# A change to a kernel

A Trainium2 kernel in raw Bass. Each change is traced through the code before it is run; then its result is given, and at the end why.

## The inputs

From the reference program:

~~~python
kernel_name = 'mk_metaformer_d1_conv_nchw256_r2_97c587'
~~~

The reference program's inputs, by name, type and shape:

~~~text
x: float32 [8, 128, 32, 32]
L0_conv_wq: float32 [256, 128, 1, 1]
L0_conv_wk: float32 [256, 128, 3, 3]
L0_conv_wv: float32 [256, 128, 3, 3]
L0_conv_mix: float32 [8, 8]
L0_conv_wo: float32 [256, 256, 1, 1]
L0_conv_bo: float32 [256]
L0_ffn_Wr: float32 [128, 8]
L0_ffn_br: float32 [8]
L0_ffn_ln_g: float32 [8, 128]
L0_ffn_ln_b: float32 [8, 128]
L0_ffn_W1: float32 [8, 128, 512]
L0_ffn_b1: float32 [8, 512]
L0_ffn_W2: float32 [8, 512, 128]
L0_ffn_b2: float32 [8, 128]
~~~

## The kernel

This version passes the check below. Parts that the changes do not touch are left out, as marked.

~~~python
import numpy as np
import concourse.bass as bass
from concourse import mybir
from contextlib import ExitStack
B, C, IMG = 8, 128, 32
TOK = IMG * IMG
HEADS, DH = 8, 32
INNER = HEADS * DH
TAPS = 9
HALFW = IMG // 2
WINO = (1, 2, 0, 3)
EXP, HID = 8, 512
SCALE = DH ** -0.5
P = 128
NB = 512
QC = 4
QT = TOK // QC
KC = TOK // P
UNITS = HEADS * QC
MROW = 3 * DH
VW = INNER + 2
# ... lines 22 to 34 left out
def wait(eng, sem, count):
    if isinstance(count, int) and count <= 0:
        return
    eng.wait_ge(sem, count)
def build(nc, x, wq, wk, wv, mix, wo, bo, wr, br, ln_g, ln_b, w1, b1, w2, b2,
# ... lines 40 to 53 left out
    with ctx:
        attn = ExitStack()
        def sem(name):
            return ctx.enter_context(nc.semaphore(name))
        def keep(name, shape, dt):
            return ctx.enter_context(nc.sbuf_tensor(name, shape, dt))
        def a_sb(name, shape, dt):
            return attn.enter_context(nc.sbuf_tensor(name, shape, dt))
        def under(name, shape):
            with ExitStack() as early:
                return early.enter_context(nc.sbuf_tensor(name, shape, f32))
        PV = [ctx.enter_context(nc.psum_tensor(f"PV{i}", [P, NB], f32)) for i in range(2)]
# ... lines 66 to 104 left out
        wch = a_sb("wch", [P, 2, 3, 4, INNER], f32r)
        wcl = a_sb("wcl", [P, 2, 3, 4, INNER], f32r)
# ... lines 107 to 115 left out
        wqh = a_sb("wqh", [P, INNER], f32r)
        wql = a_sb("wql", [P, INNER], f32r)
# ... lines 118 to 120 left out
        vh = a_sb("vh", [P, KC, VW], f32r)
        raw3 = under("raw3", [P, KC, INNER])
        vl = a_sb("vl", [P, KC, INNER], f32r)
        raw12 = under("raw12", [P, 2, 2 * KC * QT])
        raw1, raw2 = raw12[:, 0, :], raw12[:, 1, :]
        Eh = a_sb("Eh", [P, 2, KC, QT], f32r)
        El = a_sb("El", [P, 2, KC, QT], f32r)
# ... lines 128 to 130 left out
        acc = a_sb("acc", [P, KC, INNER], f32)
# ... lines 132 to 134 left out
        tmp = a_sb("tmp", [P, 2, INNER], f32)
# ... lines 136 to 144 left out
        raw_o = [raw2[:, RAWC + 2 * C + oc * INNER:RAWC + 2 * C + (oc + 1) * INNER] for oc in range(2)]
# ... lines 146 to 154 left out
        oh = Eh[:, 1, 0:4, :].rearrange("p a b -> p (a b)").rearrange("p (c t) -> p c t", c=2)
        ol = El[:, 1, 0:4, :].rearrange("p a b -> p (a b)").rearrange("p (c t) -> p c t", c=2)
        oh2 = Eh[:, 0, 0:4, :].rearrange("p a b -> p (a b)").rearrange("p (c t) -> p c t", c=2)
        ol2 = El[:, 0, 0:4, :].rearrange("p a b -> p (a b)").rearrange("p (c t) -> p c t", c=2)
# ... lines 159 to 194 left out
        Y, YT = PV[0][:, :], PV[1][:, :]
# ... lines 196 to 225 left out
        s_cv = sem("s_cv")
# ... lines 227 to 230 left out
        s_rlo = sem("s_rlo")
        s_stk = [sem(f"s_stk{i}") for i in range(2)]
        s_vhi = sem("s_vhi")
        s_vlo = sem("s_vlo")
# ... lines 235 to 454 left out
        def _(pool):
# ... lines 456 to 466 left out
            nc.gpsimd.memset(f(vh[:, :, INNER:VW]), 1.0).then_inc(s_const, 1)
# ... lines 468 to 499 left out
            def rotate(b, g):
                a, s = rot_a[g % 2], rot_s[g % 2]
                wait(pool, s_rf, b * 8 + g + 1)
                nc.gpsimd.tensor_tensor(s, s, table(sin_sb, g), ALU.mult).then_inc(s_rot, 1)
                wait(pool, s_rot, b * 8 + g + 1)
                nc.gpsimd.tensor_tensor(a, a, s, ALU.add).then_inc(s_rr, 1)
# ... lines 506 to 519 left out
            def pair(n0, prev=None, part=None, b=None):
                for k in range(2 * QC):
# ... lines 522 to 531 left out
                    if b is not None and k == 5:
                        mix_input(b + 1)
            def batch(b):
                for g in range(8):
                    rotate(b, g)
                if first(b):
                    with pool.Fori(0, HEADS // 2 - 1) as hp:
                        pair(b * UNITS + hp * 8)
                else:
                    for hp in range(HEADS // 2 - 1):
                        pair(b * UNITS + hp * 8, b - 1, hp)
                pair(b * UNITS + UNITS - 8, b=b)
# ... lines 544 to 548 left out
            wait(pool, s_pv, 2 * UNITS * B)
# ... lines 550 to 598 left out
        def _(pe):
            def mm(o, w, m, start, stop):
                return nc.tensor.matmul(o, w, m, start=start, stop=stop)
            def split3(o, wh, wl, mh, ml, start, stop):
                mm(o, wh, ml, start, False)
                mm(o, wl, mh, False, False)
                return mm(o, wh, mh, False, stop)
# ... lines 606 to 615 left out
            def prepare(n, k):
                if not isinstance(n, int) or n > 0:
                    pe.wait_ge(s_red, n * 2 * UNITS + 2 * k - 13)
# ... lines 619 to 622 left out
                if k in (2, 3):
                    mm(MX[:, 0:NB], mean_w[:, :], xt[:, (k - 2) * NB:(k - 1) * NB], True, True).then_inc(s_mean, 1)
                if k == 4:
                    wait(pe, s_sq, n + 1)
                    for j in range(KC):
                        last = mm(MX[:, 2 * j:2 * j + 2], ln_s[:, j * P:(j + 1) * P], mean_c[:, :], True, True)
                    last.then_inc(s_var, 1)
                if k in (5, 6):
# ... lines 631 to 635 left out
                    for j in range(KC // 2):
                        last = mm(MX[:, j * P:(j + 1) * P], rs[:, 1, 4 * i + j:4 * i + j + 1].to_broadcast([P, P]),
# ... lines 638 to 646 left out
            def conv_q(b, g):
                c, hf = g // 2, g % 2
                if g == 0:
                    pe.wait_ge(s_xin, b + 1)
                m = [t[:, hf * NB:(hf + 1) * NB] for t in (xh, xl)]
                split3(conv_bank(g), wqh[:, c * P:(c + 1) * P], wql[:, c * P:(c + 1) * P], m[0], m[1],
                       True, True).then_inc(s_cv, 1)
            def conv(b, cg, i):
                comp, kind, cols = WINO[i], cg // 2, slice(cg % 2 * P, (cg % 2 + 1) * P)
                if cg == 0:
                    if i == 0:
                        pe.wait_ge(s_uin, 2 * b + 2)
                    pe.wait_ge(s_rf, b * 8 + i + 1)
                elif i == 0:
                    pe.wait_ge(s_mc, b * 4 + cg)
                elif i == 1:
                    pe.wait_ge(s_ms, b * 4 + cg)
                else:
                    pe.wait_ge(s_eo, b * 8 + 2 * cg + i - 3)
                o = conv_bank(i)
                if kind == 0:
                    inner, edge = slice(0, NB - HALFW), slice(HALFW, NB)
                    wh, wl = (t[:, 0, :, comp, cols] for t in (wch, wcl))
                    mh, ml = (t[:, comp, HALFW:HALFW + NB] for t in (uh, ul))
                    mm(o, wh[:, 1, :], ml, True, False)
                    mm(o, wl[:, 1, :], mh, False, False)
                    split3(o[:, edge], wh[:, 0, :], wl[:, 0, :], mh[:, inner], ml[:, inner], False, False)
                    split3(o[:, inner], wh[:, 2, :], wl[:, 2, :], mh[:, edge], ml[:, edge], False, False)
                    mm(o, wh[:, 1, :], mh, False, True).then_inc(s_cv, 1)
                else:
                    for half in range(2):
                        oh_ = o[:, half * INNER:(half + 1) * INNER]
                        for dy in range(3):
                            at = (2 * (cg - 2) + half) * P + dy * HALFW
                            last = split3(oh_, uh[:, comp, at:at + P], ul[:, comp, at:at + P],
                                          wch[:, 1, dy, comp, :], wcl[:, 1, dy, comp, :], dy == 0, dy == 2)
                    last.then_inc(s_cv, 1)
            def out_transpose(n, hf):
                if hf == 0:
                    wait(pe, s_acc, (n + 1) * 2 * UNITS + 2)
                for c in range(2):
                    if hf == 1:
                        wait(pe, s_olo, n * 4 + c + 1)
                    for j in range(4):
                        last = nc.tensor.transpose(PV[c][:, j * P:(j + 1) * P],
                                                   acc[:, 4 * hf + j, c * P:(c + 1) * P], ident[:, :])
                    last.then_inc(s_tr, 1)
            def out_project(n, hf):
                wait(pe, s_olo, n * 4 + 2 * hf + 2)
                if hf == 1 and not apart(n, hf):
                    wait(pe, s_gate, n * 2 + 1)
                hi, lo = out_split(n, hf)
                for o in range(2):
                    for c in range(2):
                        cols = slice(o * P, (o + 1) * P)
                        last = split3(out_bank(n, hf)[:, o * NB:(o + 1) * NB], woh[:, c, cols], wol[:, c, cols],
                                      hi[:, c, :], lo[:, c, :], c == 0, c == 1)
                last.then_inc(s_wo, 1)
            def route_in(n):
                wait(pe, s_gate, n * 2 + 2)
                for j in range(KC):
                    last = nc.tensor.transpose(MX[:, j * P:(j + 1) * P], xg[:, j * P:(j + 1) * P], ident[:, :])
                last.then_inc(s_rx, 1)
                for j in range(KC):
                    last = mm(PV[0][:, j * EXP:(j + 1) * EXP], xg[:, j * P:(j + 1) * P], wr_c[:, :], True, True)
                last.then_inc(s_rt, 1)
            def prefix(n, red=None):
                wait(pe, s_mk, n + 1)
                if red is None:
                    wait(pe, s_xr, n + 1)
                else:
                    wait(pe, s_red, red)
                mm(MX[:, 0:MW], tri[:, :], mask[:, :], True, False)
                for i in range(1, KC + 1):
                    last = mm(MX[:, i * EXP:MW], ones_sq[:, :], mask[:, 0:MW - i * EXP], False, i == KC)
                last.then_inc(s_px, 1)
            def max_scores(n, k, p, head=None):
                st, q, _ = par_of(k)
                if p == 0:
                    wait(pe, s_mrow, n)
                    if q == 0:
                        wait(pe, s_stk[st], head)
                else:
                    wait(pe, s_red, 2 * n + 1)
                for i in range(2):
                    last = mm(MX[:, i * NB:(i + 1) * NB], qst[st][0:MROW, q * QT + p * P:q * QT + (p + 1) * P],
                              kst[st][0:MROW, i * NB:(i + 1) * NB], True, True)
                last.then_inc(s_mx, 1)
            def max_row(n, k):
                wait(pe, s_red, 2 * n + 2)
                for p in range(2):
                    last = mm(MX[0:1, p * P:(p + 1) * P], mcol[:, k % 2, p:p + 1], negid[:, :], True, True)
                last.then_inc(s_mt, 1)
            def scores(n, k, p, first=None):
                st, q, _ = par_of(k)
                if p == 0:
                    wait(pe, s_mrow, n + 1)
                wait(pe, s_ex, 2 * n + p - 1)
                if first is not None and p == 0:
                    pe.wait_ge(s_ms, first * 4 + 4)
                if first is not None and p == 1:
                    pe.wait_ge(s_eo, first * 8 + 8)
                for j in range(4):
                    jc = 4 * p + j
# ... lines 751 to 780 stand in the diff
                            if 1 <= k <= 5:
                                prepare(b + 1, k + 1)
                        if route is not None and k == 1 and p == 1:
                            prefix(route, 2 * n + 5)
                        values(n, k, p, range(2, 4))
                        if not (last and k == 7):
                            scores(n + 1, k + 1, p)
                        if not (last and k >= 6):
                            if last and p == 1:
                                prepared(b + 1, k + 1)
                            if route is not None and k == 1 and p == 1:
                                wait(pe, s_pr, route + 2)
                            max_scores(n + 2, k + 2, p, head)
                        values(n, k, p, range(4, KC))
            def batch(b):
                prev = None if first(b) else b - 1
# ... lines 797 to 813 stand in the diff
                conv(b, 1, 2)
                if prev is not None:
# ... lines 816 to 839 stand in the diff
                    return [None, b * 384 + hp * 96 + 96, b * 384 + hp * 96 + 192]
                if prev is None:
                    with pe.Fori(0, HEADS // 2 - 1) as hp:
                        pair(n + hp * 8, heads_next(hp), split=b * 4 + 4)
                else:
                    for hp in range(HEADS // 2 - 1):
                        pair(n + hp * 8, heads_next(hp), split=b * 4 + 4, route=prev if hp == 1 else None)
                pair(n + UNITS - 8, [None, b * 384 + 384, None], True, b)
            pe.wait_ge(s_const, 7)
            pe.wait_ge(s_trir, 1)
            pe.wait_ge(s_ones, 2)
            pe.wait_ge(s_negid, 1)
            prepare(0, 2)
            prepare(0, 3)
            prepare(0, 4)
            pe.wait_ge(s_wload, 16 * 8)
            weights(range(0, 3))
            prepare(0, 5)
            prepare(0, 6)
            weights(range(3, len(setup)))
            pe.wait_ge(s_tload, 16 * 5)
            mm(PV[0][:, 0:HEADS * HEADS], ones_row[:, :], mix_row[:, :], True, True).then_inc(s_mixp, 1)
            pe.wait_ge(t_vec, 16 * 7)
            for i in range(3):
                nc.tensor.transpose(PV[1][:, i * EXP:(i + 1) * EXP], vec_row[:, i, :], ident[0:EXP, 0:EXP])
            nc.tensor.transpose(PV[1][:, 32:64], b1_row[:, :], ident[0:EXP * HK, 0:EXP * HK])
            mm(PV[1][:, 64:64 + EXP], ones_row[:, :], br_row[:, :], True, True)
            mm(PV[1][:, 96:96 + EXP], mean_w[:, :], wr_sb[:, :], True, True)
            mm(PV[1][:, 80:80 + EXP], ones_row[:, :], rank_row[:, :], True, True).then_inc(t_col, 1)
            pe.wait_ge(s_wTlo, len(setup))
            batch(0)
            for b in range(1, B):
                batch(b)
            def bias_through(experts):
                for e in experts:
                    for k in range(HK):
                        c = e * HK + k
                        last = mm(ST[1][:, c:c + 1], w1raw[:, e, k * P:(k + 1) * P], vec_col[:, 1, e:e + 1], True, True)
                last.then_inc(t_lnb, 1)
            def x_transpose(j):
                wait(pe, t_x[j % XR], 16 * (j // XR + 1))
                wait(pe, t_xnl, j - 1)
                for i in range(4):
                    last = nc.tensor.transpose(XT[j % 2][:, i * P:(i + 1) * P], xrow[j % XR][:, i, 0:C], ident[:, :])
                last.then_inc(t_xt, 1)
            def hidden(j):
                w = wt[0][j % 2]
                wait(pe, t_w[0][j % 2], 16 * (j // 2 + 1))
                wait(pe, t_xnl, j + 1)
                for k in range(HK):
                    wait(pe, t_gl, 4 * j - 3 + k)
                    split3(H[k], w[:, k * P:(k + 1) * P], w[:, HID + k * P:HID + (k + 1) * P],
                           xnh[j % 2][:, :], xnl[j % 2][:, :], True, True).then_inc(t_h, 1)
            def y_transpose(j):
                wait(pe, t_ye, j + 1)
                wait(pe, t_yw, j)
                for i in range(4):
                    last = nc.tensor.transpose(YT[:, i * P:(i + 1) * P], yev[j % 2][:, i * P:(i + 1) * P], ident[:, :])
                last.then_inc(t_yt, 1)
            def project(j):
                w = wt[1][j % 2]
                wait(pe, t_w[1][j % 2], 16 * (j // 2 + 1))
                wait(pe, t_ye, j)
# ... lines 903 to 908 left out
            def combine(t):
                wait(pe, t_c[t % 4], 32 * (t // 4 + 1))
                wait(pe, t_ob, t - 1)
                for i in range(4):
                    o = XT[t % 2][:, i * P:(i + 1) * P]
                    mm(o, y12[t % 4][0][:, i, :], ident[:, :], True, False)
                    last = mm(o, y12[t % 4][1][:, i, :], ident[:, :], False, True)
                last.then_inc(t_cs, 1)
            out_transpose(B - 1, 0)
            pe.wait_ge(t_load, 32)
            bias_through(range(0, 2))
            out_transpose(B - 1, 1)
# ... lines 921 to 943 left out
        def _(act):
# ... lines 945 to 950 left out
            def weights(gs):
                for g in gs:
                    hi, _, srcs = setup[g]
                    act.wait_ge(s_wT, g + 1)
                    copy(hi, conv_bank(g)[:, 0:len(srcs) * P].rearrange("p (a o) -> p a o", o=P)).then_inc(s_wThi, 1)
# ... lines 956 to 964 left out
            def middle_copy(b, cg):
                act.wait_ge(s_cv, b * 20 + 4 * cg + 5)
                if cg in (1, 2):
                    act.wait_ge(s_rf, b * 8 + 2 * cg + 4)
                if cg == 3:
                    act.wait_ge(s_vlo, b * 4 + 2)
                copy(vt[1][:, :], conv_bank(0)).then_inc(s_mc, 1)
            def middle_half():
                act.wait_ge(s_wload, 16 * 8)
                for i in range(4):
                    g = raw_c[i // 2][i % 2].rearrange("o (c y x) -> o y x c", y=3, x=3)
                    copy(middle[i], g[:, :, 1, :], scale=0.5).then_inc(s_wb, 1)
            def rot_hi(b, g):
                wait(act, s_rr, b * 8 + g + 1)
                wait(act, s_sd[g % 2], b * 64 + 16 * (g // 2))
                copy(rt[:, g % 2, 0, :].bitcast(f32r), rot_a[g % 2]).then_inc(s_rhi, 1)
            def out_hi(n, hf):
                for c in range(2):
                    wait(act, s_tr, n * 4 + 2 * hf + c + 1)
                    if hf == 1 and not apart(n, hf):
                        wait(act, s_wo, n * 2 + 1)
                    copy(out_split(n, hf)[0][:, c, :], PV[c][:, :]).then_inc(s_ohi, 1)
            def gate_tanh(n, hf):
                wait(act, s_wo, n * 2 + hf + 1)
                if hf == 1:
                    wait(act, s_gate, n * 2 + 1)
                copy(eg[:, :], out_bank(n, hf)[:, NB:2 * NB], ACT.Tanh, bias=hbo[:, 0:1], scale=0.5).then_inc(s_eg, 1)
            def v_hi(b, g):
                cp, odd = g // 2, g % 2
                at = 4 * odd + 2 * cp
                act.wait_ge(s_eo, b * 8 + 5 + g)
                copy(vh[:, at:at + 2, 0:INNER], vt[odd][:, :].rearrange("p (j o) -> p j o", o=INNER)).then_inc(s_vhi, 1)
            def row_copy(n, k):
                st, q, _ = par_of(k)
                wait(act, s_mt, n + 1)
                copy(qst[st][MROW:MROW + 1, q * QT:(q + 1) * QT], MX[0:1, 0:QT]).then_inc(s_mrow, 1)
            def exps(n, k, p):
                wait(act, s_st, 2 * n + p + 1)
                copy(Eh[:, k % 2, 4 * p:4 * p + 4, :].rearrange("p a b -> p (a b)"), ST[p][:, :], ACT.Exp, scale=SCALE)
                wait(act, s_lo, 2 * n + p - 1)
                copy(E32[:, p, :], ST[p][:, :], ACT.Exp, scale=SCALE).then_inc(s_ex, 1)
            def row_transposed(n):
                wait(act, s_rx, n + 1)
                wait(act, s_xt, 16 * n + 32)
                wait(act, s_fill, 16 * (NROWS // FILL))
                copy(xr[0][:, :, 0:C], MX[:, :].rearrange("p (a c) -> p a c", c=C)).then_inc(s_xr, 1)
            def row_norm(n, g):
                wait(act, s_fac, n + 1)
                copy(xr[0][:, g, 0:C], xr[0][:, g, 0:C], ACT.Identity, bias=shift[:, g:g + 1],
                     scale=ny[:, KC + g:KC + g + 1]).then_inc(s_nx, 1)
            def second_exp(n):
                wait(act, s_rd, n + 1)
                copy(r_e[:, :], r_d[:, :], ACT.Exp).then_inc(s_re, 1)
            def pair(n0, last=False, b=None, route=None):
                for k in range(2 * QC):
                    if not (last and k == 7):
                        row_copy(n0 + k + 1, k + 1)
                        for p in range(2):
                            exps(n0 + k + 1, k + 1, p)
                        if last and k == 2:
                            square(b + 1)
                        if last and k == 6:
                            input_hi(b + 1)
                    else:
                        mixed_hi(b + 1, 0)
                        mixed_hi(b + 1, 1)
                    if route is not None:
                        if k == 0:
                            second_exp(route)
                        if k in (1, 2):
                            for g in range(4 * k - 4, 4 * k):
                                row_norm(route, g)
            def batch(b):
# ... lines 1038 to 1066 stand in the diff
                v_hi(b, 3)
                act.wait_ge(s_rlo, b * 8 + 8)
                exps(b * UNITS, 0, 1)
                if prev is None:
                    with act.Fori(0, HEADS // 2 - 1) as hp:
                        pair(b * UNITS + hp * 8)
                else:
                    for hp in range(HEADS // 2 - 1):
                        pair(b * UNITS + hp * 8, route=prev if hp == 1 else None)
                pair(b * UNITS + UNITS - 8, True, b)
            square(0)
            middle_half()
            weights(range(0, 6))
            input_hi(0)
            mixed_hi(0, 0)
            mixed_hi(0, 1)
            weights(range(6, len(setup)))
            act.wait_ge(s_mix, 2)
            act.wait_ge(t_colv, 1)
            batch(0)
            for b in range(1, B):
                batch(b)
            def weights_hi(experts):
                for e in experts:
                    copy(w1h[:, e, :], w1raw[:, e, :], scale=vec_col[:, 0, e:e + 1]).then_inc(t_whi, 1)
                    copy(w2h[:, e, :],
                         w2raw[:, e, :, :].rearrange("p k d -> p (k d)")).then_inc(t_whi, 1)
            def input_split(j):
                wait(act, t_xt, j + 1)
                if j >= 2:
                    wait(act, t_h, 4 * j - 4)
                copy(xnh[j % 2][:, :], XT[j % 2]).then_inc(t_xnh, 1)
            def gelus(j):
                i = j % 2
                for k in range(HK):
                    wait(act, t_h, 4 * j + k + 1)
                    if k == 0:
                        wait(act, t_hl, 2 * j - 2)
                        wait(act, t_y, j - 1)
                    copy(h32[:, i, k, :], H[k], ACT.Gelu, bias=f(wt[0][i][:, 2 * HID + k:2 * HID + k + 1])).then_inc(t_gl, 1)
                    if k == 2:
                        wait(act, t_gl, 4 * j + 2)
                        copy(hh[:, i, 0:2, :].rearrange("p a b -> p (a b)"),
                             h32[:, i, 0:2, :].rearrange("p a b -> p (a b)")).then_inc(t_hh, 1)
            def y_out(j):
                wait(act, t_y, j + 1)
                wait(act, t_yt, j - 1)
                copy(yev[j % 2][:, :], Y, ACT.Identity, bias=f(wt[1][j % 2][:, 2 * HID:2 * HID + 1])).then_inc(t_ye, 1)
            out_hi(B - 1, 0)
            act.wait_ge(t_load, 32)
            act.wait_ge(s_pv, 2 * UNITS * B)
            act.wait_ge(s_uin, 2 * B + 2)
            weights_hi(range(0, 1))
            out_hi(B - 1, 1)
            weights_hi(range(1, 3))
            gate_tanh(B - 1, 0)
            weights_hi(range(3, 6))
            gate_tanh(B - 1, 1)
            row_transposed(B - 1)
            weights_hi(range(6, EXP))
            second_exp(B - 1)
            for g in range(KC):
                row_norm(B - 1, g)
# ... lines 1130 to 1139 left out
        def _(dve):
# ... lines 1141 to 1143 left out
            def weights(gs):
                for g in gs:
                    hi, lo, srcs = setup[g]
                    dve.wait_ge(s_wThi, g + 1)
                    tt(lo, conv_bank(g)[:, 0:len(srcs) * P].rearrange("p (a o) -> p a o", o=P), f(hi),
# ... lines 1149 to 1189 left out
            def rotate(b, g):
                hf, bank = g % 2, conv_bank(g)
                wait(dve, s_cv, b * 20 + g + 1)
                if g >= 2:
                    wait(dve, s_rlo, b * 8 + g - 1)
                tt(rot_a[hf], bank, table(cos_sb, g), ALU.mult)
                nc.vector.stream_shuffle(rot_s[hf], bank, swap).then_inc(s_rf, 1)
# ... lines 1197 to 1201 left out
            def even_odd(b, cg, odd):
                dve.wait_ge(s_cv, b * 20 + 4 * cg + 7 + odd)
                dve.wait_ge(s_ms, b * 4 + cg + 1)
                if odd == 0:
                    tt(vt[0][:, :], conv_bank(2), vt[0][:, :], ALU.add).then_inc(s_eo, 1)
                else:
                    tt(vt[1][:, :], vt[1][:, :], conv_bank(3), ALU.subtract).then_inc(s_eo, 1)
            def turn(b, g):
                cg, odd = g // 2 - 2, g % 2
                dve.wait_ge(s_rlo, b * 8 + g - 1)
                dve.wait_ge(s_eo, b * 8 + 2 * cg + odd + 1)
                tt(rot_a[odd], vt[odd][:, :], table(cos_sb, g), ALU.mult)
                nc.vector.stream_shuffle(rot_s[odd], vt[odd][:, :], swap).then_inc(s_rf, 1)
            def rot_lo(b, g):
                wait(dve, s_rhi, b * 8 + g + 1)
                tt(rt[:, g % 2, 1, :].bitcast(f32r), rot_a[g % 2], rt[:, g % 2, 0, :], ALU.subtract).then_inc(s_rlo, 1)
            def out_lo(n, hf):
                hi, lo = out_split(n, hf)
                for c in range(2):
                    wait(dve, s_ohi, n * 4 + 2 * hf + c + 1)
                    tt(lo[:, c, :], PV[c][:, :], f(hi[:, c, :]), ALU.subtract).then_inc(s_olo, 1)
            def gate(n, hf):
                cols = slice(hf * NB, (hf + 1) * NB)
                base = n * 4 + hf * 2
                wait(dve, s_eg, n * 2 + hf + 1)
                ts(eg[:, :], eg[:, :], 1.0, 0.5, ALU.add, ALU.mult).then_inc(s_gch, 1)
                wait(dve, s_gch, base + 1)
                stt(eg[:, :], out_bank(n, hf)[:, 0:NB], bo_sb[:, 0:1], eg[:, :], ALU.add, ALU.mult).then_inc(s_gch, 1)
                wait(dve, s_gch, base + 2)
                wait(dve, s_xg, n * 16 + 16)
                tt(xg[:, cols], xg[:, cols], eg[:, :], ALU.add).then_inc(s_gate, 1)
            def v_lo(b, g):
                cp, odd = g // 2, g % 2
                at = (slice(None), slice(4 * odd + 2 * cp, 4 * odd + 2 * cp + 2), slice(0, INNER))
                wait(dve, s_vhi, b * 4 + g + 1)
                tt(vl[at], vt[odd][:, :].rearrange("p (j o) -> p j o", o=INNER), f(vh[at]), ALU.subtract).then_inc(s_vlo, 1)
            def take_max(n, k, p):
                wait(dve, s_mx, 2 * n + p + 1)
                nc.vector.tensor_reduce(mcol[:, k % 2, p:p + 1], MX[:, :], AX, ALU.max).then_inc(s_red, 1)
            def exp_lo(n, k, p):
                wait(dve, s_ex, 2 * n + p + 1)
                at = (slice(None), k % 2, slice(4 * p, 4 * p + 4), slice(None))
                tt(El[at].rearrange("p a b -> p (a b)"), E32[:, p, :], f(Eh[at]).rearrange("p a b -> p (a b)"),
                   ALU.subtract).then_inc(s_lo, 1)
            def normalise(n, k, p, head):
                wait(dve, s_pv, 2 * n + p + 1)
                nc.vector.reciprocal(rl[:, p:p + 1], PV[p][:, INNER:INNER + 1]).then_inc(s_rl, 1)
# ... lines 1249 to 1251 left out
                stt(tmp[:, p, :].rearrange("p (g d) -> p g d", d=DH), PV[p][:, 0:INNER].rearrange("p (g d) -> p g d", d=DH),
# ... lines 1253 to 1258 left out
            def clear(n):
                wait(dve, s_tr, n * 4 + 4)
                nc.vector.memset(acc[:, :, :], 0.0)
            def logits(n):
                wait(dve, s_rt, n + 1)
                nc.vector.tensor_copy(lg[:, :, :].rearrange("p a e -> p (a e)"), PV[0][:, 0:KC * EXP]).then_inc(s_lg, 1)
# ... lines 1265 to 1327 left out
                    tt(r_c[all3], r_c[all3], each(rank_sb[:, :]), ALU.mult).then_inc(s_rk, 1)
                if s == 31:
                    wait(dve, s_rk, base + 40)
                    nc.vector.tensor_reduce(r_m[:, 3, :], r_c[all3], AX, ALU.max).then_inc(s_rk, 1)
                if s == 32:
                    wait(dve, s_rk, base + 41)
                    tt(r_o2[all3], r_c[all3], over(r_m[:, 3, :]), ALU.is_equal).then_inc(s_rk, 1)
                if s == 33:
                    wait(dve, s_rk, base + 42)
                    tt(mask[:, 0:KC * EXP].rearrange("p (a e) -> p a e", e=EXP), r_o1[all3], r_o2[all3], ALU.add).then_inc(s_mk, 1)
                if s == 37:
                    wait(dve, s_px, n + 1)
                    wait(dve, s_pr, n + 1)
                    tt(r_sl[all3], MX[:, 0:KC * EXP].rearrange("p (a e) -> p a e", e=EXP), each(run[:, :]), ALU.add).then_inc(s_rk, 1)
                    wait(dve, s_rk, base + 43)
                    tt(run[:, :], run[:, :], MX[:, KC * EXP:MW], ALU.add).then_inc(s_pr, 1)
                if s == 38:
                    wait(dve, s_re, n + 1)
                    ts(r_s[:, :], r_e[:, :], 1.0, None, ALU.add).then_inc(s_rk, 1)
                if s == 39:
                    wait(dve, s_rk, base + 44)
                    nc.vector.reciprocal(xr[0][:, :, C + 1], r_s[:, :]).then_inc(s_rk, 1)
                if s == 40:
                    wait(dve, s_rk, base + 45)
                    tt(xr[1][:, :, C + 1], r_e[:, :], xr[0][:, :, C + 1], ALU.mult).then_inc(s_rk, 1)
                    nc.vector.tensor_copy(xr[0][:, :, C], code[:, 0, :]).then_inc(s_rk, 1)
                    nc.vector.tensor_copy(xr[1][:, :, C], code[:, 1, :]).then_inc(s_rk, 1)
                if s == 41:
                    wait(dve, s_rk, base + 48)
                    ts(code[:, :, :], code[:, :, :], float(-TOK), None, ALU.add).then_inc(s_rk, 1)
                    tt(r_c[all3], r_o1[all3], r_sl[all3], ALU.mult).then_inc(s_rk, 1)
                if s == 42:
                    wait(dve, s_rk, base + 50)
                    nc.vector.tensor_reduce(slotf[:, 0, :], r_c[all3], AX, ALU.add).then_inc(s_rk, 1)
                    tt(r_l2[all3], r_o2[all3], r_sl[all3], ALU.mult).then_inc(s_rk, 1)
                if s == 43:
                    wait(dve, s_rk, base + 52)
                    nc.vector.tensor_reduce(slotf[:, 1, :], r_l2[all3], AX, ALU.add).then_inc(s_rk, 1)
                if s == 44:
                    wait(dve, s_rk, base + 53)
                    nc.vector.tensor_copy(slot[:, :], slotf[:, :, :].rearrange("p c a -> p (c a)")).then_inc(s_slot, 1)
            def pair(n0, h0, last=False, b=None, prev=None, slots=None):
                for k in range(2 * QC):
                    n, head = n0 + k, h0 + k // QC
                    for p in range(2):
                        if not (last and k >= 6):
                            take_max(n + 2, k + 2, p)
                        if last and k == 6 and p == 0:
                            prepare(b + 1, 7)
                        if last and k == 7:
                            if p == 0:
                                input_lo(b + 1)
                            mixed_lo(b + 1, p)
                        normalise(n, k, p, head)
                        if slots is not None:
                            route(prev, slots + 4 * k + 2 * p)
                        if not (last and k == 7):
                            exp_lo(n + 1, k + 1, p)
                        if slots is not None:
                            route(prev, slots + 4 * k + 2 * p + 1)
                        if last and 1 <= k <= 5 and p == 0:
                            prepare(b + 1, k + 1)
            def batch(b):
# ... lines 1391 to 1401 stand in the diff
                rotate(b, 3)
                middle_sums(b, 0)
                even_odd(b, 0, 0)
                rot_lo(b, 2)
# ... lines 1406 to 1444 stand in the diff
                        pair(n + hp * 8, hp * 2)
                else:
                    for hp in range(HEADS // 2 - 1):
                        pair(n + hp * 8, hp * 2, prev=prev, slots=32 * hp if hp < 2 else None)
                pair(n + UNITS - 8, HEADS - 2, True, b)
            prepare(0, 2)
            prepare(0, 3)
            prepare(0, 4)
            mix_weights(0)
            mix_weights(1)
            weights(range(0, 2))
            prepare(0, 5)
            prepare(0, 6)
            mix_weights(2)
            mix_weights(3)
            dve.wait_ge(s_tload, 16 * 5)
            prepare(0, 7)
            weights(range(2, 6))
            input_lo(0)
            mixed_lo(0, 0)
            mixed_lo(0, 1)
            weights(range(6, len(setup)))
            dve.wait_ge(s_mixp, 1)
            nc.vector.tensor_copy(mix_sb[:, :], PV[0][:, 0:HEADS * HEADS]).then_inc(s_mix, 1)
            ts(hbo[:, :], bo_sb[:, 1:2], 0.5, None, ALU.mult).then_inc(s_mix, 1)
            dve.wait_ge(s_xin, 1)
            nc.vector.memset(acc[:, :, :], 0.0).then_inc(s_nrm, 2)
            dve.wait_ge(t_col, 1)
            nc.vector.tensor_copy(vec_col[:, :, :].rearrange("p a e -> p (a e)"), PV[1][:, 0:3 * EXP])
            nc.vector.tensor_copy(br_sb[:, :], PV[1][:, 64:64 + EXP])
            dve.wait_ge(s_tri, 3)
            nc.vector.tensor_copy(run[:, :], ebase[:, :]).then_inc(s_pr, 1)
            tt(wr_c[:, :], wr_sb[:, :], PV[1][:, 96:96 + EXP], ALU.subtract)
            nc.vector.tensor_copy(rank_sb[:, :], PV[1][:, 80:80 + EXP])
            nc.vector.tensor_copy(b1_col[:, :], PV[1][:, 32:64]).then_inc(t_colv, 1)
            batch(0)
            for b in range(1, B):
                batch(b)
            def weights_lo(experts):
                for e in experts:
                    dve.wait_ge(t_whi, 2 * e + 2)
                    stt(w1l[:, e, :], w1raw[:, e, :], vec_col[:, 0, e:e + 1], f(w1h[:, e, :]),
                        ALU.mult, ALU.subtract).then_inc(t_wlo, 1)
                    tt(w2l[:, e, :], w2raw[:, e, :, :].rearrange("p k d -> p (k d)"), f(w2h[:, e, :]),
                       ALU.subtract).then_inc(t_wlo, 1)
            def tile_list():
                dve.wait_ge(t_cst, 4)
                dve.wait_ge(s_pr, B + 1)
                def link(i, instruction):
                    instruction.then_inc(t_lk, 1)
                    dve.wait_ge(t_lk, i)
                def rows(v, m, n):
                    return v.rearrange("p (o n) -> p o n", o=1).to_broadcast([P, m, n])
                def cols(v, m, n):
                    return v.rearrange("p (m o) -> p m o", o=1).to_broadcast([P, m, n])
                link(1, tt(cnt[:, :], run[:, :], ebase[:, :], ALU.subtract))
                link(2, tt(cmp[all3], cols(cnt[:, :], EXP, 2 * EXP), rows(thr[:, :], EXP, 2 * EXP), ALU.is_gt))
                link(3, nc.vector.tensor_reduce(tiles[:, :], cmp[all3], AX, ALU.add))
                link(4, tt(cml[all3], ltri[all3], rows(tiles[:, :], EXP, EXP), ALU.mult))
                link(5, nc.vector.tensor_reduce(cum[:, :], cml[all3], AX, ALU.add))
                link(6, ts(drop[:, :], tiles[:, :], float(-NB), float(NTOK), ALU.mult, ALU.add))
                link(7, tt(ge[all3], cols(jt[:, :], NT + 1, EXP), rows(cum[:, :], NT + 1, EXP), ALU.is_ge))
                link(8, tt(gd[all3], ge[all3], rows(drop[:, :], NT + 1, EXP), ALU.mult))
# ... lines 1508 to 1514 left out
            def gelu_lo(j, half):
                i = j % 2
                low, exact, high = (t[:, i, 2 * half:2 * half + 2, :].rearrange("p a b -> p (a b)") for t in (hl, h32, hh))
# ... lines 1518 to 1523 left out
                tt(low, exact, f(high), ALU.subtract).then_inc(t_hl, 1)
# ... lines 1525 to 1539 left out
            out_lo(B - 1, 0)
            out_lo(B - 1, 1)
            gate(B - 1, 0)
            gate(B - 1, 1)
# ... lines 1544 to 1609 left out
~~~

## The check

Each version is built for the chip and then run in the instruction-level simulator with its race detector on. The run must end, and the outputs must be finite and agree with the reference within bounds. A version can fail by a data race, a semaphore race, a deadlock, NaN or inf, wrong values, a read of memory that it has not written, or a refusal by the build. The simulator fills memory that was never written with NaN and refuses most reads of bytes that still belong to an earlier tile. The race detector takes semaphore waits and drains, with what follows from them, as order. Queue order serves between TensorE's matmuls and transposes, except in the row-tile case below; on another engine it does not order a compute instruction's write after an earlier compute instruction's read, whatever the distance. It also counts as data races, when nothing orders them, two engines on one PSUM bank and 32-partition quadrant, reads included; two matmuls from different row tiles of one tiling mode into one bank and quadrant; and two Pool instructions in which different Q7 cores both read or both write the same 16 partitions, the cores being counted from each operand's start partition. A wait on an engine's compute instruction covers its earlier compute instructions. Most reads of SBUF or PSUM bytes last written under another tensor's name are refused, padding included.

## Change 1, to the kernel above

~~~diff
--- before.py
+++ after.py
@@ -751,30 +751,33 @@
                     last = mm(ST[p][:, j * QT:(j + 1) * QT], kst[st][:, jc * P:(jc + 1) * P],
                               qst[st][:, q * QT:(q + 1) * QT], True, True)
                 last.then_inc(s_st, 1)
-            def values(n, k, p, jcs):
+            def values(n, k, p, jcs, low=None):
                 e = k % 2
+                hi, lo = ([t[:, e, jc, p * P:(p + 1) * P] for jc in range(KC)] for t in (Eh, El))
                 for jc in jcs:
                     if jc == 0:
                         wait(pe, s_nrm, 2 * n + p + 1)
                     if p == 0 and jc % 4 == 0:
                         wait(pe, s_ex, 2 * n + jc // 4 + 1)
-                    hi = Eh[:, e, jc, p * P:(p + 1) * P]
-                    mm(PV[p][:, 0:VW], hi, vh[:, jc, :], jc == 0, False)
-                    mm(PV[p][:, 0:INNER], hi, vl[:, jc, :], False, False)
+                    mm(PV[p][:, 0:VW], hi[jc], vh[:, jc, :], jc == 0, False)
+                if low is not None:
+                    pe.wait_ge(s_vlo, low)
+                for jc in jcs:
+                    mm(PV[p][:, 0:INNER], hi[jc], vl[:, jc, :], False, False)
                 for jc in jcs:
                     if p == 0 and jc % 4 == 0:
                         wait(pe, s_lo, 2 * n + jc // 4 + 1)
-                    last = mm(PV[p][:, 0:VW], El[:, e, jc, p * P:(p + 1) * P], vh[:, jc, :], False, jc == KC - 1)
+                    last = mm(PV[p][:, 0:VW], lo[jc], vh[:, jc, :], False, jc == KC - 1)
                 if KC - 1 in jcs:
                     last.then_inc(s_pv, 1)
             def pair(n0, stk_next, last=False, b=None, split=None, route=None):
                 if split is not None:
-                    wait(pe, s_vlo, split)
+                    wait(pe, s_vhi, split)
                 for k in range(2 * QC):
                     n = n0 + k
                     head = stk_next[(k + 2) // QC] if (k + 2) % QC == 0 else None
                     for p in range(2):
-                        values(n, k, p, range(0, 2))
+                        values(n, k, p, range(0, 2), split if k == 0 and p == 0 else None)
                         if p == 0 and not (last and k == 7):
                             max_row(n + 1, k + 1)
                         if last and p == 1:
@@ -797,17 +800,17 @@
                 n = b * UNITS
                 conv_q(b, 0)
                 conv_q(b, 1)
+                conv_q(b, 2)
+                conv(b, 0, 0)
                 if prev is not None:
                     out_transpose(prev, 0)
-                conv_q(b, 2)
                 conv_q(b, 3)
-                conv(b, 0, 0)
-                if prev is not None:
-                    out_transpose(prev, 1)
                 conv(b, 0, 1)
                 if prev is not None:
                     out_project(prev, 0)
                 conv(b, 0, 2)
+                if prev is not None:
+                    out_transpose(prev, 1)
                 conv(b, 0, 3)
                 conv(b, 1, 0)
                 conv(b, 1, 1)
@@ -816,24 +819,24 @@
                     out_project(prev, 1)
                 conv(b, 1, 3)
                 conv(b, 2, 0)
+                conv(b, 2, 1)
                 if prev is not None:
                     route_in(prev)
-                conv(b, 2, 1)
                 conv(b, 2, 2)
-                conv(b, 2, 3)
                 if prev is not None:
                     pe.wait_ge(s_xr, b + 0)
                 max_scores(n, 0, 0, b * 384 + 96)
+                conv(b, 2, 3)
+                max_scores(n, 0, 1)
                 conv(b, 3, 0)
-                max_scores(n, 0, 1)
+                max_row(n, 0)
                 conv(b, 3, 1)
-                max_row(n, 0)
+                max_scores(n + 1, 1, 0)
                 conv(b, 3, 2)
                 scores(n, 0, 0, b)
-                max_scores(n + 1, 1, 0)
+                max_scores(n + 1, 1, 1)
                 conv(b, 3, 3)
                 scores(n, 0, 1, b)
-                max_scores(n + 1, 1, 1)
                 if prev is not None:
                     pe.wait_ge(s_lg, b + 0)
                 def heads_next(hp):
@@ -1038,29 +1041,28 @@
                 prev = None if first(b) else b - 1
                 if prev is not None:
                     out_hi(prev, 0)
-                middle_copy(b, 0)
                 rot_hi(b, 0)
                 rot_hi(b, 1)
+                middle_copy(b, 0)
+                rot_hi(b, 2)
                 if prev is not None:
                     gate_tanh(prev, 0)
-                rot_hi(b, 2)
-                if prev is not None:
                     out_hi(prev, 1)
                 rot_hi(b, 3)
+                rot_hi(b, 4)
                 middle_copy(b, 1)
-                rot_hi(b, 4)
                 if prev is not None:
                     gate_tanh(prev, 1)
                 rot_hi(b, 5)
                 middle_copy(b, 2)
-                rot_hi(b, 6)
                 if prev is not None:
                     row_transposed(prev)
+                rot_hi(b, 6)
                 v_hi(b, 0)
+                rot_hi(b, 7)
                 v_hi(b, 1)
-                rot_hi(b, 7)
+                row_copy(b * UNITS, 0)
                 middle_copy(b, 3)
-                row_copy(b * UNITS, 0)
                 v_hi(b, 2)
                 act.wait_ge(s_rlo, b * 8 + 7)
                 exps(b * UNITS, 0, 0)
@@ -1391,11 +1393,9 @@
                 prev = None if first(b) else b - 1
                 n = b * UNITS
                 rotate(b, 0)
+                rotate(b, 1)
                 if prev is not None:
                     out_lo(prev, 0)
-                rotate(b, 1)
-                if prev is not None:
-                    clear(prev)
                 rot_lo(b, 0)
                 rotate(b, 2)
                 rot_lo(b, 1)
@@ -1406,39 +1406,41 @@
                 if prev is not None:
                     gate(prev, 0)
                 turn(b, 4)
-                rot_lo(b, 3)
                 if prev is not None:
                     out_lo(prev, 1)
+                rot_lo(b, 3)
                 even_odd(b, 0, 1)
                 turn(b, 5)
+                if prev is not None:
+                    clear(prev)
                 middle_sums(b, 1)
+                rot_lo(b, 4)
+                rot_lo(b, 5)
                 if prev is not None:
                     gate(prev, 1)
-                rot_lo(b, 4)
                 even_odd(b, 1, 0)
+                turn(b, 6)
                 even_odd(b, 1, 1)
-                rot_lo(b, 5)
-                turn(b, 6)
                 turn(b, 7)
                 middle_sums(b, 2)
-                even_odd(b, 2, 0)
                 if prev is not None:
                     logits(prev)
+                even_odd(b, 2, 0)
+                take_max(n, 0, 0)
                 rot_lo(b, 6)
+                even_odd(b, 2, 1)
+                take_max(n, 0, 1)
+                rot_lo(b, 7)
                 v_lo(b, 0)
-                even_odd(b, 2, 1)
-                take_max(n, 0, 0)
                 v_lo(b, 1)
-                rot_lo(b, 7)
-                take_max(n, 0, 1)
                 middle_sums(b, 3)
+                take_max(n + 1, 1, 0)
                 even_odd(b, 3, 0)
-                take_max(n + 1, 1, 0)
+                take_max(n + 1, 1, 1)
                 v_lo(b, 2)
                 even_odd(b, 3, 1)
                 exp_lo(n, 0, 0)
                 v_lo(b, 3)
-                take_max(n + 1, 1, 1)
                 exp_lo(n, 0, 1)
                 if prev is None:
                     with dve.Fori(0, HEADS // 2 - 1) as hp:
~~~

### Trace

1. Hunks in the diff's order.
- `values`: Eh/El slices are built as lists. The `vl` products move into a second loop, with an optional `pe.wait_ge(s_vlo, low)` ahead of them. The banks are PV[p].
- `pair`: the opening wait changes from `s_vlo` to `s_vhi`. `low` is passed at k == 0, p == 0.
- PE `batch`, first part: `conv_q(b, 2)` and `conv(b, 0, 0)` now precede `out_transpose(prev, 0)`. `conv_q(b, 3)` now follows both, and `out_transpose(prev, 1)` moves behind `conv(b, 0, 2)`. The conv banks and `s_cv` are touched.
- PE `batch`, second part: `conv(b, 2, 1)`, `route_in`, `max_scores`, `max_row` and `conv(b, 2, 3)` are reordered. MX, `s_mx`, `s_mt` and `s_cv` are touched.
- ACT `batch`: `middle_copy`, `rot_hi`, `gate_tanh`, `row_transposed`, `v_hi` and `row_copy` are reordered.
- DVE `batch`: `rotate(b, 1)`, `clear`, `out_lo`, `rot_lo`, `turn`, `take_max` and `v_lo` are reordered.

2. `values`, first trip n=0, k=0, p=0, jcs 0..1. The hi products need Eh and `vh`: `wait(pe, s_ex, 1)` stands in the first loop, and `wait(pe, s_vhi, 4)` precedes the pair. ACT issues the four `v_hi` in order, each with an increment, so 4b+4 covers them. The `vl` products stand behind `pe.wait_ge(s_vlo, 4b+4)`. For jcs 4..7 the `s_ex` wait at jc=4 is met in the first loop before any hi use, and `s_lo` is waited for in the third. The start flag stays on jc == 0, the first matmul of the group, and the stop flag on the last. This hunk holds.

3. `s_cv` numbering. Every `conv_q` and `conv` adds 1, on PE, in program order. Before the change, batch 0 gave q0=1, q1=2, q2=3, q3=4, conv(0,0)=5, conv(0,1)=6. After it: q0=1, q1=2, q2=3, conv(0,0)=4, q3=5, conv(0,1)=6. Two values have changed owner, 4 and 5. The waits that use those values need a look.

4. Value 5 is used by `middle_copy(b, 0)`: `act.wait_ge(s_cv, b * 20 + 4 * cg + 5)`, which is 5. It reads `conv_bank(0)`, written by conv(0,0). A count of 5 now means q3 is done, and conv(0,0) is earlier on PE, so this reader is safe. It only waits longer.

5. Value 4 is used by `rotate(b, 3)`: `wait(dve, s_cv, b * 20 + g + 1)`, which is 4 for b=0. It reads `bank = conv_bank(3)` in `tt(rot_a[hf], bank, ...)` and in the `stream_shuffle`. The count 4 is now reached when conv(0,0) completes. `conv_q(0, 3)`, which writes `conv_bank(g)` with g=3 through `split3`, is issued only after that. Its increment is the fifth. Can anything else hold DVE until q3 has completed?

6. DVE order before `rotate(b, 3)`: rotate 0, rotate 1, rot_lo 0, rotate 2, rot_lo 1, then rotate 3 directly. `rotate(b, 3)` also waits `s_rlo` >= b*8+2, which is DVE's own rot_lo 1. `rot_lo(b, 1)` waits `s_rhi` >= 2. On ACT `rot_hi(b, 0)` and `rot_hi(b, 1)` now stand ahead of `middle_copy(b, 0)`, so `s_rhi` = 2 carries nothing of `s_cv` = 5. Pool's `rotate(b, 1)` waits `s_rf` >= 2 and its own `s_rot`, which again leads back to `s_cv` >= 2. The `s_sd` wait at b=0 is for 0. `middle_sums(b, 0)`, whatever its omitted lines wait for, stands after rotate 3 on DVE. No printed chain from conv_q(0,3) reaches rotate 3.

7. In the other direction, does `conv_q(0, 3)` wait for DVE? It waits only when g == 0, on `s_xin`. So the TensorE writes to `conv_bank(3)` and the VectorE reads of it are unordered both ways. That the actual timing may put the reads late, behind the Pool and ACT chain of rot_lo 1, is not order. The Trainium skill's PSUM page says that a TensorE write and a VectorE read on one bank and quadrant must be guarded by a semaphore and otherwise collide. The mapping of `conv_bank` is in omitted lines, but writer and reader name the same argument, 3.

8. Batch 1 has the same shape: q3 becomes increment 25 and rotate 3 waits for 24. With prev set, `out_transpose(prev, 0)` stands between conv(1,0,0) and q3, so the real gap widens. There the DVE's `out_lo(prev, 0)` needs `s_ohi`, ACT's `out_hi(prev, 0)`, which comes from the transposes. Those still precede q3, so nothing orders q3 itself.

9. Later `s_cv` users: conv(b,1,i) to conv(b,3,i) keep their relative order, since `route_in`, `max_scores` and `max_row` do not increment `s_cv`. `even_odd` values 7+4cg+odd remain right. The fault is confined to q3.

10. Deadlock check at b=0. conv(0,0) needs `s_rf` >= 1 (rotate 0) and `s_uin` 2. conv(3,0) needs `s_mc` 3, middle_copy 2, which needs `s_rf` 8, turn 7, then `s_rlo` 6, rot_lo 5 with rot_hi 5 ahead of middle_copy 2. `turn(b, 6)` waits `s_eo` 3, even_odd(1,0), placed just before it. `row_copy(0)` waits `s_mt` 1 from `max_row(n, 0)`, which waits `s_red` 2; take_max(0,1) stands behind even_odd(2,1) and thus conv(2,3), issued earlier. `max_scores(n + 1, 1, 0)` needs `s_mrow` 1, and row_copy now precedes middle_copy 3. `max_scores(n + 1, 1, 1)` needs `s_red` 3, take_max(1,0), ahead of even_odd(3,0). No cycle appears.

11. `clear` moved behind `turn(b, 5)` keeps its `wait(dve, s_tr, n * 4 + 4)`. out_transpose(prev, 1) follows conv(b,0,2) and needs olo 1 and 2, from out_lo(prev, 0) far earlier. No printed line makes this circular.

12. Weighing: the run should get through the opening of batch 0 without a hang, and the first fault met is the unordered pair conv_q(0,3) write against rotate(0,3) read. It is missing as an ordering on every schedule. `s_cv` is raised by PE alone in order, so this is not an ambiguous increment. Wrong values would be only a consequence on an unlucky timing. The forecast is a data race on the PSUM bank of `conv_bank(3)`.

Verdict before the run: it fails with a data race (chance of passing: 4 in 100).

### Result

The version failed with a data race.

~~~text
PsumBankConflict: PSUM bank conflict (core 0): DVE READ(ST1) and the earlier PE WRITE(ST1) both use PSUM bank 5, partitions 0-31, and nothing orders them: the earlier instruction is PE instruction #101 and engine DVE is only synchronized with PE instructions through #98.
Prior Instruction I-5964 :  PE Matmult out=[dt.float32@ST1_set+512:[[1024, 128], [1, 512]]] in=[dt.float32r@xh_set+512:[[1024, 128], [1, 512]], dt.float32r@wqh_set+128:[[256, 128], [1, 128]]] start_tensor_calc=False stop_tensor_calc=True tile_size=(128, 128) tile_position=(0, 0)  update:S[s_cv]++1
Current Instruction I-32836 : DVE TensorTensor wait:S[s_rlo]>=2 out=[dt.float32@E32_set+1024:[[2048, 128], [1, 512]]] in=[dt.float32@ST1_set+512:[[1024, 128], [1, 512]], dt.float32@cos_sb_set+512:[[1024, 128], [1, 512]]] op=AluOpType.mult 
~~~

## Trying a fix

Step 5 found this fault. PE instruction #101 is `conv_q(0, 3)`, the fifth `s_cv` increment, writing ST1+512, bank 5; DVE's `tt` in `rotate(0, 3)` is synchronized only through #98 by a count of 4. Group 3 must wait for b*20+5; groups 0 to 2 keep theirs.

~~~diff
--- before.py
+++ after.py
@@ -1192,5 +1192,5 @@
             def rotate(b, g):
                 hf, bank = g % 2, conv_bank(g)
-                wait(dve, s_cv, b * 20 + g + 1)
+                wait(dve, s_cv, b * 20 + g + 1 + g // 3)
                 if g >= 2:
                     wait(dve, s_rlo, b * 8 + g - 1)
~~~

The term `g // 3` is 0 for groups 0 to 2 and 1 for group 3, so `rotate(b, 3)` waits for the increment of its own write. PE needs only rotate 0 before `conv_q(b, 3)`, and in later batches the transposes of finished sums, so no cycle arises. The new order stays. The main risk is a second fault behind the first, likely in `take_max(n, 0, 0)` ahead of `rot_lo(b, 6)`, whose stacking loads are left out. Chance of passing: 77 in 100.

The patched version passed the check.

The check passed, so in the simulator `g // 3` closes the race and no second fault showed; the version was not run on a chip. The patch cures: group 3 waits for its own write, and the change's order stays whole. Issuing `conv_q(b, 3)` before `conv(b, 0, 0)` would also give its write the fourth count that `g + 1` asks for. "PE needs only rotate 0" is false: `pe.wait_ge(s_uin, 2 * b + 2)` stands there too, and `conv_q(b, 0)` waits for `s_xin`. The lines that raise these two semaphores are left out, so the absence of a cycle through them rests on the passing run. The stacking-load risk was a guess.

## Why change 1 failed

The deciding rule is that a wait must reach the count raised by the instruction it depends on, unless another chain of waits already orders the two; the counts come from the code's arithmetic. Before the change, `conv_q(b, 3)` was issued fourth, so `g + 1` matched for every group. On a chip the skill's PSUM page makes the gap real: such an overlap raises an error and mostly reads wrong data, and a read that comes earlier still gets stale data.

The trace in hindsight. The forecast was right, and by the right cause. Steps 3 and 5 decided it with the recount, and step 6 ruled out the `s_rlo`, `s_rhi` and Pool chain. Step 7 leaned on the left-out `conv_bank` mapping; the message settles it as ST1, bank 5. The failing run stopped in batch 0, so it tested neither step 8's batch 1 numbers nor steps 2, 10 and 11 (`s_vhi`, the absence of a cycle, `clear`). The patched version ran through with those lines as they were, which agrees with steps 2, 10 and 11, though no run tested one of them alone.

To carry over. When instructions that share one counting semaphore are reordered on their engine, renumber every increment and compare each fixed wait value with the instruction that now raises it, above all where the waits on the other engines were left as they were.
